# A change to a kernel

A Trainium2 kernel in raw Bass. Each change is traced through the code before it is run; then its result is given, and at the end why.

## The inputs

From the reference program:

~~~python
kernel_name = 'mk_flamingo_gated_d1_seqx_r4_16dc65'
~~~

The reference program's inputs, by name, type and shape:

~~~text
x: float32 [8, 256, 512]
ctx_2048: float32 [8, 256, 512]
mask_SxS2_bc0: bool [256, 256]
mask_BxS2_bk0: bool [8, 256]
g_xattn: float32 [1]
g_ffn: float32 [1]
L0_xattn_Wq: float32 [512, 512]
L0_xattn_bq: float32 [512]
L0_xattn_Wk: float32 [128, 512]
L0_xattn_bk: float32 [128]
L0_xattn_Wv: float32 [128, 512]
L0_xattn_bv: float32 [128]
L0_xattn_Wo: float32 [512, 512]
L0_xattn_bo: float32 [512]
L0_ffn_gate_w: float32 [512, 1536]
L0_ffn_up_w: float32 [512, 1536]
L0_ffn_down_w: float32 [1536, 512]
L0_ffn_gate_scale: float32 [1536]
L0_ffn_up_scale: float32 [1536]
L0_ffn_down_scale: float32 [512]
~~~

## The kernel

This version passes the check below. Parts that the changes do not touch are left out, as marked.

~~~python
import concourse.bass as bass
from concourse import mybir
from contextlib import ExitStack
NB, L, D = 8, 256, 512
H, G, HD = 32, 8, 16
HPG = H // G
F = 1536
P = 128
TT = L // P
KT = D // P
FT = F // P
PAIRS = H // 2
KV = G * HD
SX = 4.0
SWQK = 16.0
SWVO = 256.0
SQK = SX * SWQK
SSC = SQK * SQK * 4.0
SM = 2048.0
SA = 64.0
SF = 64.0
BIG = 1.0e30
STEPS = 32
SUMS_AT = 2
WHEN = {
    ("load_c", 0): -62, ("cT", 0): -60, ("cT", 1): -58, ("k", 0): -56, ("put_k", 0): -55, ("get_k", 0): -31,
    ("load_x", 0): -62, ("stats1", 0): -60, ("power", 0): -59, ("shift1", 0): -59, ("norm1", 0): -51,
    ("xT", 0): -50, ("xT", 1): -44, ("q", 0): -38, ("q", 1): -36, ("put_q", 0): -34, ("get_q", 0): -31,
    ("v", 0): -30, ("pad_row", 0): -30, ("padc", 0): -2,
    ("mrow", 0): -5, ("rows", 0): -4, ("mrow", 1): 11, ("rows", 1): 12,
    ("gather", 0): 19, ("den", 0): 35, ("gather", 1): 35, ("recip", 0): 39, ("load_xb", 0): 18, ("add_bo", 0): 21,
    ("spread", 0): 42, ("split_att", 0): 43, ("spread", 1): 44, ("split_att", 1): 45,
    ("out", 0): 48, ("out", 1): 50, ("power", 1): 51, ("shift2", 0): 51, ("norm2", 0): 53,
    ("x2T", 0): 54, ("x2T", 1): 56,
    **{("gu", c): 59 + 2 * c for c in range(FT)}, **{("fuse", c): 60 + 2 * c for c in range(FT)},
    **{("fsplit", c): 62 + 2 * c for c in range(FT)},
    ("down_a", 0): 83, ("down_b", 0): 85, ("down_a", 1): 87, ("down_b", 1): 89,
    ("add_y", 0): 86, ("store", 0): 87, ("add_y", 1): 90, ("store", 1): 91,
}
ROWS_AT = ((WHEN["mrow", 1] - SUMS_AT) // 4, (WHEN["mrow", 0] + STEPS - SUMS_AT) // 4)
CHAINS = {
    "a": [("cT", 0), ("cT", 1), ("k", 0), ("xT", 0), ("xT", 1), ("q", 0), ("q", 1), ("v", 0)],
    "b": [("spread", 0), ("spread", 1), ("out", 0), ("out", 1), ("x2T", 0), ("x2T", 1)],
    "c": [("gu", c) for c in range(FT)] + [("down", 0), ("down", 1)],
}
A_USES, B_USES, C_USES = (len(chain) for chain in CHAINS.values())
A_HIGH = A_USES - 1
A_PLACE = {piece: n + 1 for n, piece in enumerate(CHAINS["a"])}
BANK = {
    **{piece: 0 for chain in "ab" for piece in CHAINS[chain]},
    **{piece: 1 + n % 2 for n, piece in enumerate(CHAINS["c"])},
}
SETUP = ["Wk", "columns", "Wq0", "Wq1", "Wq2", "Wq3", "Wv", "mask", "Wo0", "Wo1", "Wo2", "Wo3"]
SETUP_AT = {0: (0, 2), 5: (2, 6), 22: (6, 8), 28: (8, 12)}
GATES_AT = 24
RING = 4
def bank_waits(piece, b):
    when = {**WHEN, ("down", 0): WHEN["down_a", 0], ("down", 1): WHEN["down_a", 1]}
    lines, counts = list(when), {}
    for name, chain in CHAINS.items():
        last = []
# ... lines 62 to 71 left out
def past(eng, sem, count):
    if not isinstance(count, int) or count > 0:
        eng.wait_ge(sem, count)
def place(j):
    at = L * (2 * (j % 2) + j // 2)
    return slice(at, at + L)
def there(r, off):
    return not isinstance(r, int) or 0 <= r + off < NB
def xattn_ffn(nc, x, ctx, mask_qk, mask_pad, g_att, g_ffn, Wq, bq, Wk, bk, Wv, bv, Wo, bo,
              gate_w, up_w, down_w, gate_s, up_s, down_s, ident_in, spread_in, out):
    f32, f16, f8, u8 = mybir.dt.float32, mybir.dt.float16, mybir.dt.float8e4, mybir.dt.uint8
    ALU, ACT, AX = mybir.AluOpType, mybir.ActivationFunctionType, mybir.AxisListType
    es = ExitStack()
    with es:
        def sb(name, shape, dt):
            return es.enter_context(nc.sbuf_tensor(name, shape, dt))
        def sem(name):
            return es.enter_context(nc.semaphore(name))
# ... lines 90 to 94 left out
        ident, spread = sb("ident", [P, P], f32), sb("spread", [2 * H, KT, P], f16)
# ... lines 96 to 109 left out
        xin, xn = sb("xin", [P, TT, D], f32), sb("xn", [P, TT, D], f32)
        cin = sb("cin", [P, TT, D], f32)
        xh, xl = sb("xh", [P, KT, L], f16), sb("xl", [P, KT, L], f16)
        ch, cl = sb("ch", [P, KT, L], f16), sb("cl", [P, KT, L], f16)
        qh, ql = sb("qh", [P, KT, L], f16), sb("ql", [P, KT, L], f16)
        kh, kl = sb("kh", [P, L], f16), sb("kl", [P, L], f16)
        qs = [sb(f"qs{i}", [P, PAIRS, L], f16) for i in range(2)]
        ks = [sb(f"ks{i}", [P, G, L], f16) for i in range(2)]
        va = [sb(f"va{i}", [P, TT, G, 32], f32) for i in range(2)]
        mq = [sb(f"mq{i}", [P, TT, L], f32) for i in range(2)]
        padrow = sb("padrow", [P, L], f32)
        padc = [sb(f"padc{i}", [P, TT], f32) for i in range(2)]
        mx, junk = sb("mx", [P, TT, H], f32), sb("junk", [P, 2 * HPG, L], mybir.dt.bfloat16)
        nm_h, nm_l = sb("nm_h", [H // 2, L], f16), sb("nm_l", [H // 2, L], f16)
        ws = sb("ws", [P, 4, HPG, L], f32)
        un = sb("un", [P, G, L], f32)
        att_u, att, den, rden = sb("att_u", [P, KT, L], f32), sb("att", [P, KT, L], f32), sb("den", [H, L], f32), sb("rden", [H, L], f32)
        rd = sb("rd", [2 * H, L], f16)
        at_h, at_l = sb("at_h", [P, KT, L], f16), sb("at_l", [P, KT, L], f16)
        xb, x2n = sb("xb", [P, TT, D], f32), sb("x2n", [P, TT, D], f32)
        x2 = [sb(f"x2_{i}", [P, TT, D], f32) for i in range(2)]
        h2_h, h2_l = sb("h2_h", [P, KT, L], f16), sb("h2_l", [P, KT, L], f16)
        th, ga = sb("th", [P, RING, L], f32), sb("ga", [P, RING, L], f32)
# ... lines 133 to 145 left out
        sc = [es.enter_context(nc.psum_tensor(f"sc{i}", [P, 2 * D], f32)) for i in range(2)]
        av = es.enter_context(nc.psum_tensor("av", [P, D], f32))
        work = [es.enter_context(nc.psum_tensor(f"work{i}", [P, D], f32)) for i in range(3)]
        q_dram = nc.dram_tensor("q_scratch", [2, D, L], f16, kind="Internal").ap()
        k_dram = nc.dram_tensor("k_scratch", [2, KV, L], f16, kind="Internal").ap()
# ... lines 151 to 154 left out
        ld_x, ld_c, ld_xb = sem("ld_x"), sem("ld_c"), sem("ld_xb")
# ... lines 156 to 159 left out
        a_ready, a_high, a_free = sem("a_ready"), sem("a_high"), sem("a_free")
        b_ready, b_free = sem("b_ready"), sem("b_free")
        c_ready, c_free = sem("c_ready"), sem("c_free")
        stats = [sem("stats1"), sem("stats2")]
# ... lines 164 to 166 left out
        shift = [sem("shift1"), sem("shift2")]
        normed = [sem("normed1"), sem("normed2")]
# ... lines 169 to 171 left out
        exp_done, av_ready, un_ready = sem("exp_done"), sem("av_ready"), sem("un_ready")
        mr_ready, mr_high, mr_free, mr_in = sem("mr_ready"), sem("mr_high"), sem("mr_free"), sem("mr_in")
# ... lines 174 to 183 left out
        x_v = x.rearrange("b (t p) f -> b p t f", p=P)
        c_v = ctx.rearrange("b (t p) f -> b p t f", p=P)
# ... lines 186 to 190 left out
        def iterations(eng, steps):
            for r in (-2, -1, 0, 1):
                steps(r, r % 2)
            with eng.Fori(1, 3) as j:
                for odd in (0, 1):
                    steps(2 * j + odd, odd)
            for r in (6, 7, 8, 9):
                steps(r, r % 2)
        def pieces(r, par, step):
            for (name, n), at in WHEN.items():
                if at % STEPS == step and there(r, -(at // STEPS)):
                    yield name, n, r - at // STEPS, (par - at // STEPS) % 2
        def m_unit(r, step):
            u, k = step // 4, step % 4
            if k > 1:
                return None
            off, g = (0, 5 + u) if u < 3 else (1, u - 3)
            return (off, g, k) if there(r, off) else None
        def weight(name):
            if name in ("Wk", "Wv"):
                return (wk_h[:, :, :], wk_l[:, :, :], SWQK) if name == "Wk" else (wv_h[:, :, :], wv_l[:, :, :], SWVO)
            k = int(name[2])
            return (wq_h[:, k, :], wq_l[:, k, :], SWQK) if name[1] == "q" else (wo_h[:, k, :], wo_l[:, k, :], SWVO)
        block = es.enter_context(nc.Block())
        @block.sync
        def _(sp):
            def passed(s, n):
                past(sp, s, n)
                if not isinstance(n, int):
                    sp.sem_inc(sp_passed, 1)
            sp.dma_start(ident[:, :], ident_in).then_inc(ld_ident, 16)
            sp.dma_start(st_k[:, :], Wk).then_inc(ld_wk, 16)
            sp.dma_start(cin[:, :, :], c_v[0]).then_inc(ld_c, 16)
            sp.dma_start(padc_u8[:, :], mask_pad.rearrange("b (t p) -> (b t) p", p=P)).then_inc(ld_cols, 16)
            sp.dma_start(rows_in[row_bq:row_bk, :], bq.rearrange("(t p) -> t p", p=P)).then_inc(ld_cols, 16)
            sp.dma_start(rows_in[row_bk:row_gs, :], bk.rearrange("(t p) -> t p", p=P)).then_inc(ld_cols, 16)
            sp.dma_start(rows_in[row_gs:row_us, :], gate_s.rearrange("(t p) -> t p", p=P)).then_inc(ld_cols, 16)
            sp.dma_start(rows_in[row_us:row_us + FT, :], up_s.rearrange("(t p) -> t p", p=P)).then_inc(ld_cols, 16)
            sp.dma_start(xin[:, :, :], x_v[0]).then_inc(ld_x, 16)
            sp.dma_start(st_q[:, :, :], Wq.rearrange("(t p) i -> p t i", p=P)).then_inc(ld_wq, 16)
            sp.dma_start(st_v[:, :], Wv).then_inc(ld_wv, 16)
# ... lines 232 to 234 left out
            sp.dma_start(tg[:, 1:2], g_ffn.partition_broadcast(P)).then_inc(ld_small, 16)
            sp.dma_start(spread[:, :, :], spread_in).then_inc(ld_small, 16)
            sp.dma_start(tgbo[:, :], bo.partition_broadcast(P)).then_inc(ld_small, 16)
            sp.dma_start(dsb[:, :], down_s.partition_broadcast(P)).then_inc(ld_small, 16)
# ... lines 239 to 242 left out
                sp.sem_inc(stored[t], 16)
            def slab(s):
                sp.wait_ge(f8_done, s - 1)
                dst = st_f[s % 2][:, :]
                if s >= 2 * KT:
                    dst = dst.rearrange("p (c n) -> p c n", c=3)
                sp.dma_start(dst, slabs[s][0]).then_inc(ld_f[s % 2], 16)
            def steps(r, par):
                for step in range(STEPS):
                    if isinstance(r, int) and r == -2 and step == 20:
                        sp.wait_ge(set_ready, 6)
                        sp.dma_start(st_q[:, :, :], Wo.rearrange("(t p) i -> p t i", p=P)).then_inc(ld_wo, 16)
                    for name, n, b, odd in pieces(r, par, step):
                        first = isinstance(b, int) and b == 0
                        if name == "load_x" and not first:
                            passed(normed[0], 2 * b)
                            sp.dma_start(xin[:, :, :], x_v[b]).then_inc(ld_x, 16)
                        if name == "load_c" and not first:
                            passed(a_ready, A_USES * (b - 1) + A_PLACE["cT", 1])
                            sp.dma_start(cin[:, :, :], c_v[b]).then_inc(ld_c, 16)
                        if name == "load_xb":
                            passed(b_free, B_USES * (b - 1) + 4)
                            sp.dma_start(xb[:, :, :], x_v[b]).then_inc(ld_xb, 16)
                        if name == "put_q":
                            passed(a_free, A_USES * b + A_PLACE["q", 1])
# ... lines 268 to 294 left out
                        if name == "rows":
                            passed(mr_free, 2 * b + n + 1)
                            for v, rows in ((0, nm_h), (1, nm_l)):
                                for hf in range(2):
                                    row = 64 * hf + 3 * HD + v
                                    sp.dma_start(qs[odd][row:row + 1, 8 * n:8 * n + 8, :],
                                                 rows[8 * hf:8 * hf + 8, :]).then_inc(mr_in, 16)
                        if name == "den":
                            passed(un_ready, 8 * (b + 1))
# ... lines 304 to 327 left out
        def _(pool):
            def passed(s, n):
                past(pool, s, n)
                if not isinstance(n, int):
                    pool.sem_inc(pool_passed, 1)
# ... lines 333 to 338 left out
            for i in range(2):
                last = pool.memset(ks[i][:, :, :], SM).then_inc(sm_rows, 1)
            pool.wait_ge(consts_pool, 1)
            def power(which, count):
                passed(vareps[which], count)
                pool.tensor_tensor(rs[which][:, :], ve[which][:, :], mhalf[:, :], ALU.pow).then_inc(rstd[which], 1)
            def pad_row(b, p_):
                if isinstance(b, int) and b == 0:
                    pool.wait_ge(ld_rows, 16)
                    pool.wait_ge(masks_f, 2)
                passed(mq_ready, 2 * b)
                pool.tensor_copy(padrow[:, :], padr_u8[:, b, :]).then_inc(mq_sum, 1)
                passed(mq_sum, 2 * b + 1)
                pool.tensor_scalar(padrow[:, :], padrow[:, :], -BIG, None, ALU.mult).then_inc(mq_sum, 1)
                passed(mq_sum, 2 * b + 2)
                passed(m_free, 16 * (b - 1))
                for t in range(TT):
                    pool.tensor_tensor(mq[p_][:, t, :], mask_q[:, t, :], padrow[:, :], ALU.add).then_inc(mq_ready, 1)
            def steps(r, par):
                for step in range(STEPS):
                    for name, n, b, odd in pieces(r, par, step):
                        if name == "pad_row":
                            pad_row(b, odd)
                        if name == "power":
                            power(n, b + 1)
                        if name == "fuse":
                            passed(c_free, C_USES * b + n + 1)
                            passed(fl_ready, FT * b + n + 1)
                            pool.tensor_tensor(ff[:, n % RING, :], ga[:, n % RING, :], up[:, n % RING, :],
                                               ALU.mult).then_inc(ff_done, 1)
                        if name == "fsplit":
                            split_low(b, n)
                        if name == "split_att":
                            passed(at_high, 2 * b + n + 1)
                            pool.tensor_tensor(at_l[:, 2 * n:2 * n + 2, :], att[:, 2 * n:2 * n + 2, :],
                                               at_h[:, 2 * n:2 * n + 2, :], ALU.subtract).then_inc(at_ready, 1)
                        if name == "add_y":
                            passed(c_free, C_USES * b + FT + n + 1)
                            pool.tensor_tensor(yt[:, n, :], yt[:, n, :], x2[odd][:, n, :], ALU.add).then_inc(y_ready, 1)
                        if name == "add_bo":
                            if isinstance(b, int) and b == 0:
                                pool.wait_ge(gates_ready, 1)
                            passed(ld_xb, 16 * (b + 1))
                            for t in range(TT):
                                last = pool.tensor_tensor(xb[:, t, :], xb[:, t, :], tgbo[:, :], ALU.add)
                            last.then_inc(xb_ready, 1)
                        if name == "padc":
                            if isinstance(b, int) and b == 0:
                                pool.wait_ge(columns_ready, 1)
                            passed(t_free, 16 * (b - 1))
                            cols = (padc_all[:, TT * b:TT * b + TT] if isinstance(b, int) else
                                    padc_all[:, bass.ds(TT * b, TT)])
                            pool.tensor_copy(padc[odd][:, :], cols).then_inc(padc_ready, 1)
            def split_low(b, c):
                passed(ff_high, FT * b + c + 1)
                if c == 0:
                    passed(c_ready, C_USES * b)
                pool.tensor_tensor(f_l[:, c, :], ff[:, c % RING, :], f_h[:, c, :], ALU.subtract).then_inc(fl_ready, 1)
            iterations(pool, steps)
        @block.scalar
        def _(act):
            def set_up(first, behind):
                for n in range(first, behind):
                    bank = sc[n % 4 // 2][:, D * (n % 2):D * (n % 2) + D]
                    if SETUP[n][0] == "W":
                        w_h, _, scale = weight(SETUP[n])
                        act.wait_ge(set_ready, n + 1)
                        act.activation(w_h, bank, ACT.Copy, scale=scale).then_inc(set_high, 1)
            def to_f8(s):
                act.wait_ge(ld_f[s % 2], 16 * (s // 2 + 1))
                src = st_f[s % 2][:, :]
                if s >= 2 * KT:
                    src = src.rearrange("p (c n) -> p c n", c=3)
                act.activation(slabs[s][1], src, ACT.Copy, saturate=False).then_inc(f8_done, 1)
            def steps(r, par):
                for step in range(STEPS):
                    u = step // 4
                    if isinstance(r, int) and r == -2 and step in SETUP_AT:
                        set_up(*SETUP_AT[step])
                    if isinstance(r, int) and r == -2 and step == GATES_AT:
                        act.wait_ge(ld_small, 96)
                        act.activation(tg[:, :], tg[:, :], ACT.Tanh).then_inc(tanh_g, 1)
                    if step == SUMS_AT and there(r, -1):
                        sums(r - 1, 7)
                    if step % 4 == SUMS_AT and u and there(r, 0):
                        sums(r, u - 1)
                    for name, n, b, odd in pieces(r, par, step):
                        if name == "norm1":
                            past(act, shift[0], b + 1)
                            past(act, a_ready, A_USES * (b - 1) + A_PLACE["xT", 1])
                            for t in range(TT):
                                act.activation(xn[:, t, :], xin[:, t, :], ACT.Identity, bias=nb_[0][:, t:t + 1],
                                               scale=rs[0][:, t:t + 1]).then_inc(normed[0], 1)
                        if name == "norm2":
                            past(act, shift[1], b + 1)
                            past(act, b_ready, B_USES * (b - 1) + 6)
                            for t in range(TT):
                                act.activation(x2n[:, t, :], x2[odd][:, t, :], ACT.Identity, bias=nb_[1][:, t:t + 1],
                                               scale=rs[1][:, t:t + 1]).then_inc(normed[1], 1)
                        if name == "xT":
                            act.wait_ge(a_ready, A_USES * b + A_PLACE[name, n])
                            act.activation(xh[:, 2 * n:2 * n + 2, :], work[BANK[name, n]][:, :].rearrange("p (k l) -> p k l", k=2), ACT.Copy).then_inc(a_high, 1)
                        if name == "q":
                            act.wait_ge(a_ready, A_USES * b + A_PLACE[name, n])
                            past(act, q_out, 32 * b)
                            act.activation(qh[:, 2 * n, :], work[BANK[name, n]][:, 0:L], ACT.Identity, bias=bq_c[:, 2 * n:2 * n + 1])
                            act.activation(qh[:, 2 * n + 1, :], work[BANK[name, n]][:, L:2 * L], ACT.Identity,
                                           bias=bq_c[:, 2 * n + 1:2 * n + 2]).then_inc(a_high, 1)
                        if name == "cT":
                            act.wait_ge(a_ready, A_USES * b + A_PLACE[name, n])
                            act.activation(ch[:, 2 * n:2 * n + 2, :], work[BANK[name, n]][:, :].rearrange("p (k l) -> p k l", k=2), ACT.Copy,
                                           scale=SX).then_inc(a_high, 1)
                        if name == "k":
                            if isinstance(b, int) and b == 0:
                                act.wait_ge(set_free, 2)
                            act.wait_ge(a_ready, A_USES * b + A_PLACE[name, n])
                            past(act, k_out, 32 * b)
                            act.activation(kh[:, :], work[BANK[name, n]][:, 0:L], ACT.Identity, bias=bk_c[:, :]).then_inc(a_high, 1)
                        if name == "mrow":
                            act.wait_ge(mr_ready, 2 * b + n + 1)
                            past(act, mr_in, 64 * (2 * b + n))
                            act.activation(nm_h[:, :], av[0:H // 2, 0:L], ACT.Copy, scale=-1.0 / SM).then_inc(mr_high, 1)
                        if name == "split_att":
                            act.wait_ge(b_free, B_USES * b + n + 1)
                            past(act, b_ready, B_USES * (b - 1) + 4)
                            act.activation(at_h[:, 2 * n:2 * n + 2, :], att[:, 2 * n:2 * n + 2, :], ACT.Copy).then_inc(at_high, 1)
                        if name == "x2T":
                            act.wait_ge(b_ready, B_USES * b + n + 5)
                            past(act, c_ready, C_USES * (b - 1) + FT)
                            act.activation(h2_h[:, 2 * n:2 * n + 2, :], work[BANK[name, n]][:, :].rearrange("p (k l) -> p k l", k=2), ACT.Copy).then_inc(x2_high, 1)
                        if name == "gu":
                            act.wait_ge(c_ready, C_USES * b + n + 1)
                            act.wait_ge(ff_done, FT * b + n + 1)
                            act.activation(up[:, n % RING, :], work[BANK[name, n]][:, L:2 * L], ACT.Copy,
                                           scale=fuse_s[:, n:n + 1])
                            act.activation(th[:, n % RING, :], work[BANK[name, n]][:, 0:L], ACT.Tanh,
                                           scale=tanh_s[:, n:n + 1]).then_inc(tanh_done, 1)
                        if name == "fsplit":
                            split_high(b, n)
                    if step % 4 > 1 and there(r, 0):
                        n = 16 * r + 2 * u + step % 4 - 1
                        act.wait_ge(t_free, n)
                        unit = 2 * (u % 2) + step % 4 - 2
                        act.activation(ws[:, unit, :, :], ws[:, unit, :, :], ACT.Exp, scale=1.0 / SSC).then_inc(exp_done, 1)
                    if isinstance(r, int) and (r == -1 or r == 0 and step < 16) and step % 4 == 3:
                        s = step // 4 + (0 if r == -1 else 8)
                        if s < len(slabs):
                            to_f8(s)
            def split_high(b, c):
                act.wait_ge(ff_done, RING + FT * b + c + 1)
                if c == 0:
                    past(act, c_ready, C_USES * b)
                act.activation(f_h[:, c, :], ff[:, c % RING, :], ACT.Copy).then_inc(ff_high, 1)
            def sums(b, g):
                act.wait_ge(av_ready, 8 * b + g + 1)
                past(act, att_in[g // 4], 128 * b)
                past(act, den_in, 64 * b)
                act.activation(un[:, g, :], av[:, 0:L], ACT.Copy).then_inc(un_ready, 1)
            iterations(act, steps)
        @block.vector
        def _(dve):
            def passed(s, n):
                past(dve, s, n)
                if not isinstance(n, int):
                    dve.sem_inc(dve_passed, 1)
            def gates():
                dve.wait_ge(tanh_g, 1)
                dve.tensor_scalar(tgbo[:, :], tgbo[:, :], tg[:, 0:1], None, ALU.mult)
                dve.tensor_scalar(tgo[:, :], tg[:, 0:1], 1.0 / (SWVO * SA), None, ALU.mult)
                dve.tensor_scalar(dsb[:, :], dsb[:, :], tg[:, 1:2], 1.0 / SF, ALU.mult, ALU.mult).then_inc(gates_ready, 1)
# ... lines 509 to 532 left out
            dve.wait_ge(ld_cols, 80)
            dve.tensor_copy(rows_in[0:NB * TT, :], padc_u8[:, :]).then_inc(rows_f, 1)
            def tile_stats(which, b, t, src):
                dve.bn_stats(bst[which][:, t, :], src[:, t, :]).then_inc(stats[which], 1)
            def piece(name, n, b, odd):
# ... lines 538 to 542 left out
                if name in ("shift1", "shift2"):
                    i = int(name[-1]) - 1
                    dve.wait_ge(rstd[i], b + 1)
                    dve.scalar_tensor_tensor(out=nb_[i][:, :], in0=mv[i][:, :, 0], scalar=-1.0, in1=rs[i][:, :],
                                             op0=ALU.mult, op1=ALU.mult).then_inc(shift[i], 1)
                if name == "xT":
                    dve.wait_ge(a_high, A_HIGH * b + A_PLACE[name, n])
                    dve.tensor_tensor(xl[:, 2 * n:2 * n + 2, :], work[BANK[name, n]][:, :].rearrange("p (k l) -> p k l", k=2),
                                      xh[:, 2 * n:2 * n + 2, :], ALU.subtract).then_inc(a_free, 1)
                if name == "q":
                    dve.wait_ge(a_high, A_HIGH * b + A_PLACE[name, n])
                    dve.scalar_tensor_tensor(out=ql[:, 2 * n, :], in0=work[BANK[name, n]][:, 0:L], scalar=bq_c[:, 2 * n:2 * n + 1],
                                             in1=qh[:, 2 * n, :], op0=ALU.add, op1=ALU.subtract)
                    dve.scalar_tensor_tensor(out=ql[:, 2 * n + 1, :], in0=work[BANK[name, n]][:, L:2 * L], scalar=bq_c[:, 2 * n + 1:2 * n + 2],
                                             in1=qh[:, 2 * n + 1, :], op0=ALU.add, op1=ALU.subtract).then_inc(a_free, 1)
                if name == "cT":
                    dve.wait_ge(a_high, A_HIGH * b + A_PLACE[name, n])
                    dve.scalar_tensor_tensor(out=cl[:, 2 * n:2 * n + 2, :], in0=work[BANK[name, n]][:, :].rearrange("p (k l) -> p k l", k=2),
                                             scalar=SX, in1=ch[:, 2 * n:2 * n + 2, :], op0=ALU.mult,
                                             op1=ALU.subtract).then_inc(a_free, 1)
                if name == "k":
                    dve.wait_ge(a_high, A_HIGH * b + A_PLACE[name, n])
                    dve.scalar_tensor_tensor(out=kl[:, :], in0=work[BANK[name, n]][:, 0:L], scalar=bk_c[:, :],
                                             in1=kh[:, :], op0=ALU.add, op1=ALU.subtract).then_inc(a_free, 1)
                if name == "v":
                    dve.wait_ge(a_ready, A_USES * b + A_PLACE[name, n])
                    if isinstance(b, int) and b < 2:
                        dve.wait_ge(consts_pool, 1)
                    past(dve, av_ready, 8 * (b - 1))
                    for t in range(TT):
                        last = dve.scalar_tensor_tensor(
                            out=va[odd][:, t, :, 0:HD],
                            in0=work[BANK[name, n]][:, KV * t:KV * (t + 1)].rearrange("p (g d) -> p g d", d=HD),
                            scalar=1.0 / (SX * SWVO), in1=bv_b[:, :].rearrange("p (g d) -> p g d", d=HD),
                            op0=ALU.mult, op1=ALU.add)
                    last.then_inc(a_free, 1)
                if name == "mrow":
                    dve.wait_ge(mr_high, 2 * b + n + 1)
                    dve.scalar_tensor_tensor(out=nm_l[:, :], in0=av[0:H // 2, 0:L], scalar=-1.0 / SM, in1=nm_h[:, :],
                                             op0=ALU.mult, op1=ALU.subtract).then_inc(mr_free, 1)
                if name == "recip":
                    dve.wait_ge(den_in, 64 * (b + 1))
                    dve.reciprocal(rden[:, :], den[:, :]).then_inc(recip_done, 1)
                    dve.wait_ge(recip_done, b + 1)
                    past(dve, b_ready, B_USES * (b - 1) + 2)
                    dve.tensor_scalar(rd[0:H, :], rden[:, :], SA, None, ALU.mult).then_inc(rd_high, 1)
                    dve.wait_ge(rd_high, b + 1)
                    dve.scalar_tensor_tensor(out=rd[H:2 * H, :], in0=rden[:, :], scalar=SA, in1=rd[0:H, :], op0=ALU.mult,
                                             op1=ALU.subtract).then_inc(rd_ready, 1)
                if name == "spread":
                    dve.wait_ge(b_ready, B_USES * b + n + 1)
                    dve.wait_ge(att_in[n], 128 * (b + 1))
                    dve.tensor_tensor(att[:, 2 * n:2 * n + 2, :], work[BANK[name, n]][:, :].rearrange("p (k l) -> p k l", k=2),
                                      att_u[:, 2 * n:2 * n + 2, :], ALU.mult).then_inc(b_free, 1)
                if name == "out":
                    dve.wait_ge(b_ready, B_USES * b + n + 3)
                    dve.wait_ge(xb_ready, b + 1)
                    past(dve, y_ready, 2 * (b - 1))
                    dve.scalar_tensor_tensor(out=x2[odd][:, n, :], in0=work[BANK[name, n]][:, :], scalar=tgo[:, :], in1=xb[:, n, :],
                                             op0=ALU.mult, op1=ALU.add).then_inc(b_free, 1)
                    dve.wait_ge(b_free, B_USES * b + n + 3)
                    tile_stats(1, b, n, x2[odd])
                    if n == 1:
                        variance(1, b)
                if name == "x2T":
                    dve.wait_ge(x2_high, 2 * b + n + 1)
                    dve.tensor_tensor(h2_l[:, 2 * n:2 * n + 2, :], work[BANK[name, n]][:, :].rearrange("p (k l) -> p k l", k=2),
                                      h2_h[:, 2 * n:2 * n + 2, :], ALU.subtract).then_inc(b_free, 1)
                if name == "gu":
                    dve.wait_ge(tanh_done, FT * b + n + 1)
                    dve.wait_ge(ff_done, FT * b + n + 1)
                    dve.scalar_tensor_tensor(out=ga[:, n % RING, :], in0=th[:, n % RING, :], scalar=1.0,
                                             in1=work[BANK[name, n]][:, 0:L], op0=ALU.add,
                                             op1=ALU.mult).then_inc(c_free, 1)
                if name == "down_b":
                    dve.wait_ge(c_ready, C_USES * b + FT + n + 1)
                    dve.wait_ge(stored[n], 16 * (b + 1))
                    dve.tensor_tensor(yt[:, n, :], work[BANK["down", n]][:, :], dsb[:, :], ALU.mult).then_inc(c_free, 1)
            def variance(which, b):
                passed(stats[which], 2 * (b + 1))
                for t in range(TT):
                    last = dve.bn_aggr(mv[which][:, t, :], bst[which][:, t, :])
                last.then_inc(bnagg[which], 1)
                dve.wait_ge(bnagg[which], b + 1)
                dve.tensor_scalar(ve[which][:, :], mv[which][:, :, 1], 1e-5, 1.0 / (SX * SX), ALU.add,
                                  ALU.mult).then_inc(vareps[which], 1)
            def steps(r, par):
                for step in range(STEPS):
                    u, k = step // 4, step % 4
                    unit = m_unit(r, step)
                    if unit is not None:
                        off, g, t = unit
                        b, p_ = r + off, (par if off == 0 else 1 - par)
                        past(dve, mq_ready, 2 * (b + 1))
                        past(dve, m_free, 16 * b + 2 * g + t - 1)
                        passed(m_ready, 16 * b + 2 * g + t + 1)
                        for j in range(HPG):
                            pair, hf = 2 * g + j // 2, j % 2
                            col = 16 * (g // 4) + 8 * hf + pair % 8
                            last = dve.tensor_tensor_reduce(junk[:, HPG * t + j, :], sc[k][:, place(j)], mq[p_][:, t, :], 1.0,
                                                            -3.4e38, ALU.add, ALU.max, mx[:, t, col:col + 1])
                        last.then_inc(m_free, 1)
                    if k > 1 and there(r, 0):
                        kt = k - 2
                        past(dve, padc_ready, r + 1)
                        dve.wait_ge(t_ready, 16 * r + 2 * u + kt + 1)
                        past(dve, av_ready, 8 * r + u - 1)
                        dve.scalar_tensor_tensor(
                            out=ws[:, 2 * (u % 2) + kt, :, :], in0=sc[kt][:, :].rearrange("p (j l) -> p j l", j=HPG),
                            scalar=padc[par][:, kt:kt + 1], in1=mask_k[:, kt:kt + 1, :].broadcast_to([P, HPG, L]),
                            op0=ALU.add, op1=ALU.add).then_inc(t_free, 1)
                    late = pieces(r, par, step - 1) if step else pieces(r - 1, 1 - par, STEPS - 1)
                    for name, n, b, odd in late:
                        piece(name, n, b, odd)
                    if isinstance(r, int) and r == -2:
                        if step == 14:
                            dve.wait_ge(ld_mask, 16)
                            dve.tensor_copy(mask_f[:, :, :], mask_u8[:, :, :]).then_inc(masks_f, 1)
                            dve.wait_ge(masks_f, 1)
                        if step in SETUP_AT:
                            set_up(*SETUP_AT[step])
                        if step == GATES_AT:
                            gates()
            iterations(dve, steps)
        @block.tensor
        def _(pe):
            mm = pe.matmul
            THREE = lambda wh, wl, dh, dl: ((wh, dh), (wh, dl), (wl, dh))
# ... lines 671 to 698 left out
            def work_bank(piece, b):
                for chain, count in bank_waits(piece, b).items():
                    past(pe, {"a": a_free, "b": b_free, "c": c_free}[chain], count)
                return work[BANK[piece]]
            def maxima(b, g, t, p_, k):
                if g == 0 and t == 0:
                    pe.wait_ge(qs_in, 96 * (b + 1))
                    pe.wait_ge(ks_in, 96 * (b + 1))
                    if isinstance(b, int) and b == 0:
                        pe.wait_ge(set_free, len(SETUP))
                past(pe, m_free, 16 * b + 2 * g - 1 + t)
                past(pe, t_free, 16 * (b - 1) + 2 * (g + 2) + t + 1 if g < 6 else 16 * b + 2 * (g - 6) + t + 1)
                for j in range(HPG):
                    pair, at = 2 * g + j // 2, 64 * (j % 2)
                    last = mm(sc[k][:, place(j)], qs[p_][at:at + 3 * HD, pair, t * P:(t + 1) * P],
                              ks[p_][at:at + 3 * HD, g, :], start=True, stop=True)
                last.then_inc(m_ready, 1)
            def scores(b, g, kt, p_):
                if g in (0, 4) and kt == 0:
                    pe.wait_ge(mr_in, 64 * (2 * b + g // 4 + 1))
                past(pe, t_free, 16 * b + 2 * g + kt - 1)
                done = 16 * b + 2 * (g + 5) + kt + 1
                past(pe, m_free, min(done, 16 * NB) if isinstance(done, int) else done)
                for j in range(HPG):
                    pair, at = 2 * g + j // 2, 64 * (j % 2)
                    last = mm(sc[kt][:, place(j)], ks[p_][at:at + 3 * HD + 2, g, kt * P:(kt + 1) * P],
                              qs[p_][at:at + 3 * HD + 2, pair, :], start=True, stop=True)
                last.then_inc(t_ready, 1)
            def weighted(b, g, p_):
                pe.wait_ge(exp_done, 16 * b + 2 * g + 2)
                past(pe, un_ready, 8 * b + g)
                rows = 2 * b + (1 if g < ROWS_AT[0] else 2 if g < ROWS_AT[1] else 3)
                past(pe, mr_free, min(rows, 2 * NB) if isinstance(rows, int) else rows)
                for kt in range(TT):
                    for j in range(HPG):
                        last = mm(av[32 * j:32 * (j + 1), 0:L], va[p_][:, kt, g, :],
                                  ws[:, 2 * (g % 2) + kt, 2 * (j % 2) + j // 2, :],
                                  start=kt == 0, stop=kt == TT - 1)
                last.then_inc(av_ready, 1)
            def piece(name, n, b):
                if name == "xT":
                    if n == 0:
                        pe.wait_ge(normed[0], 2 * (b + 1))
                    bank = work_bank((name, n), b)
                    for i in range(2):
                        for t in range(TT):
                            last = pe.transpose(bank[:, L * i + P * t:L * i + P * (t + 1)],
                                                xn[:, t, (2 * n + i) * P:(2 * n + i + 1) * P], ident[:, :])
                    last.then_inc(a_ready, 1)
                if name == "q":
                    if isinstance(b, int) and b == 0 and n == 0:
                        pe.wait_ge(set_free, 6)
                    bank = work_bank((name, n), b)
                    for i in range(2):
                        cols = slice((2 * n + i) * P, (2 * n + i + 1) * P)
                        for k in range(KT):
                            for s, (w, d) in enumerate(THREE(wq_h, wq_l, xh, xl)):
                                last = mm(bank[:, L * i:L * (i + 1)], w[:, k, cols], d[:, k, :], start=k == 0 and s == 0,
                                          stop=k == KT - 1 and s == 2)
                    last.then_inc(a_ready, 1)
                if name == "cT":
                    if n == 0:
                        pe.wait_ge(ld_c, 16 * (b + 1))
                    bank = work_bank((name, n), b)
                    for i in range(2):
                        for t in range(TT):
                            last = pe.transpose(bank[:, L * i + P * t:L * i + P * (t + 1)],
                                                cin[:, t, (2 * n + i) * P:(2 * n + i + 1) * P], ident[:, :])
                    last.then_inc(a_ready, 1)
                if name == "k":
                    if isinstance(b, int) and b == 0:
                        pe.wait_ge(set_free, 1)
                    bank = work_bank((name, n), b)
                    for k in range(KT):
                        for s, (w, d) in enumerate(THREE(wk_h, wk_l, ch, cl)):
                            last = mm(bank[:, 0:L], w[:, k, :], d[:, k, :], start=k == 0 and s == 0,
                                      stop=k == KT - 1 and s == 2)
                    last.then_inc(a_ready, 1)
                if name == "v":
                    if isinstance(b, int) and b == 0:
                        pe.wait_ge(set_free, 7)
                    bank = work_bank((name, n), b)
                    for t in range(TT):
                        for k in range(KT):
                            for s, (w, d) in enumerate(THREE(wv_h, wv_l, ch, cl)):
                                last = mm(bank[:, KV * t:KV * (t + 1)], d[:, k, t * P:(t + 1) * P], w[:, k, :],
                                          start=k == 0 and s == 0, stop=k == KT - 1 and s == 2)
                    last.then_inc(a_ready, 1)
                if name == "mrow":
                    pe.wait_ge(m_free, 16 * b + 8 * (n + 1))
# ... lines 789 to 808 left out
                if name == "x2T":
                    if n == 0:
                        pe.wait_ge(normed[1], 2 * (b + 1))
                    bank = work_bank((name, n), b)
                    for i in range(2):
# ... lines 814 to 831 left out
                if name in ("down_a", "down_b"):
                    half = name == "down_b"
                    bank = work[BANK["down", n]] if half else work_bank(("down", n), b)
                    if n == 0:
                        pe.wait_ge(fl_ready, RING + FT * b + (FT if half else FT // 2))
                    if not isinstance(b, int):
                        pe.sem_inc(pe_passed, 1)
# ... lines 839 to 844 left out
            def steps(r, par):
                for step in range(STEPS):
                    u, k = step // 4, step % 4
                    if isinstance(r, int) and r == -2 and step in SETUP_AT:
                        set_up(*SETUP_AT[step])
                    unit = m_unit(r, step)
                    if unit is not None:
                        off, g, t = unit
                        maxima(r + off, g, t, par if off == 0 else 1 - par, k)
                    if k > 1 and there(r, 0):
                        scores(r, u, k - 2, par)
                    if step == SUMS_AT and there(r, -1):
                        weighted(r - 1, 7, 1 - par)
                    if k == SUMS_AT and u and there(r, 0):
                        weighted(r, u - 1, par)
                    for name, n, b, odd in pieces(r, par, step):
                        piece(name, n, b)
            iterations(pe, steps)
_INS = ["x", "ctx_2048", "mask_SxS2_bc0", "mask_BxS2_bk0", "g_xattn", "g_ffn", "L0_xattn_Wq", "L0_xattn_bq",
        "L0_xattn_Wk", "L0_xattn_bk", "L0_xattn_Wv", "L0_xattn_bv", "L0_xattn_Wo", "L0_xattn_bo", "L0_ffn_gate_w",
        "L0_ffn_up_w", "L0_ffn_down_w", "L0_ffn_gate_scale", "L0_ffn_up_scale", "L0_ffn_down_scale"]
def kernel(**inputs):
    import numpy as np
    import concourse.bacc as bacc
# ... lines 869 to 871 left out
    to = np.zeros((2, H, KT, P), np.float16)
# ... lines 873 to 877 left out
    for name in _INS + list(consts):
# ... lines 879 to 882 left out
        args.append(nc.dram_tensor(f"in_{name}", a.shape, mybir.dt.from_np(a.dtype), kind="ExternalInput").ap())
    args.append(nc.dram_tensor("out_x", (NB, L, D), mybir.dt.float32, kind="ExternalOutput").ap())
# ... lines 885 to 888 left out
~~~

## The check

Each version is built for the chip and then run in the instruction-level simulator with its race detector on. The run must end, and the outputs must be finite and agree with the reference within bounds. A version can fail by a data race, a semaphore race, a deadlock, NaN or inf, wrong values, a read of memory that it has not written, or a refusal by the build. The simulator fills memory that was never written with NaN and refuses most reads of bytes that still belong to an earlier tile.

## Change 1, to the kernel above

~~~diff
--- before.py
+++ after.py
@@ -21,23 +21,20 @@
 SF = 64.0
 BIG = 1.0e30
 STEPS = 32
-SUMS_AT = 2
+SUMS_AT = (1, 2)
 WHEN = {
-    ("load_c", 0): -62, ("cT", 0): -60, ("cT", 1): -58, ("k", 0): -56, ("put_k", 0): -55, ("get_k", 0): -31,
-    ("load_x", 0): -62, ("stats1", 0): -60, ("power", 0): -59, ("shift1", 0): -59, ("norm1", 0): -51,
+    ("load_c", 0): -64, ("load_x", 0): -64, ("cT", 0): -60, ("cT", 1): -59, ("k", 0): -56, ("put_k", 0): -55,
+    ("get_k", 0): -31, ("stats1", 0): -60, ("power", 0): -59, ("shift1", 0): -59, ("norm1", 0): -51,
     ("xT", 0): -50, ("xT", 1): -44, ("q", 0): -38, ("q", 1): -36, ("put_q", 0): -34, ("get_q", 0): -31,
-    ("v", 0): -30, ("pad_row", 0): -30, ("padc", 0): -2,
-    ("mrow", 0): -5, ("rows", 0): -4, ("mrow", 1): 11, ("rows", 1): 12,
-    ("gather", 0): 19, ("den", 0): 35, ("gather", 1): 35, ("recip", 0): 39, ("load_xb", 0): 18, ("add_bo", 0): 21,
-    ("spread", 0): 42, ("split_att", 0): 43, ("spread", 1): 44, ("split_att", 1): 45,
-    ("out", 0): 48, ("out", 1): 50, ("power", 1): 51, ("shift2", 0): 51, ("norm2", 0): 53,
-    ("x2T", 0): 54, ("x2T", 1): 56,
-    **{("gu", c): 59 + 2 * c for c in range(FT)}, **{("fuse", c): 60 + 2 * c for c in range(FT)},
-    **{("fsplit", c): 62 + 2 * c for c in range(FT)},
-    ("down_a", 0): 83, ("down_b", 0): 85, ("down_a", 1): 87, ("down_b", 1): 89,
-    ("add_y", 0): 86, ("store", 0): 87, ("add_y", 1): 90, ("store", 1): 91,
+    ("v", 0): -30, ("pad_row", 0): -30, ("padc", 0): -2, ("mrow", 0): -5, ("rows", 0): -4, ("mrow", 1): 11,
+    ("rows", 1): 12, ("gather", 0): 19, ("den", 0): 35, ("gather", 1): 35, ("recip", 0): 38, ("load_xb", 0): 18,
+    ("add_bo", 0): 21, ("spread", 0): 42, ("split_att", 0): 43, ("spread", 1): 44, ("split_att", 1): 45,
+    ("out", 0): 48, ("out", 1): 50, ("power", 1): 51, ("shift2", 0): 51, ("norm2", 0): 53, ("x2T", 0): 54,
+    ("x2T", 1): 56, **{("gu", c): 59 + 2 * c for c in range(FT)}, **{("fuse", c): 60 + 2 * c for c in range(FT)},
+    **{("fsplit", c): 62 + 2 * c for c in range(FT)}, ("down_a", 0): 83, ("down_b", 0): 87, ("down_a", 1): 85,
+    ("down_b", 1): 89, ("add_y", 0): 88, ("store", 0): 89, ("add_y", 1): 90, ("store", 1): 91,
 }
-ROWS_AT = ((WHEN["mrow", 1] - SUMS_AT) // 4, (WHEN["mrow", 0] + STEPS - SUMS_AT) // 4)
+ROWS_AT = ((WHEN["mrow", 1] - SUMS_AT[1]) // 4, (WHEN["mrow", 0] + STEPS - SUMS_AT[1]) // 4)
 CHAINS = {
     "a": [("cT", 0), ("cT", 1), ("k", 0), ("xT", 0), ("xT", 1), ("q", 0), ("q", 1), ("v", 0)],
     "b": [("spread", 0), ("spread", 1), ("out", 0), ("out", 1), ("x2T", 0), ("x2T", 1)],
@@ -49,6 +46,7 @@
 BANK = {
     **{piece: 0 for chain in "ab" for piece in CHAINS[chain]},
     **{piece: 1 + n % 2 for n, piece in enumerate(CHAINS["c"])},
+    ("cT", 1): 1,
 }
 SETUP = ["Wk", "columns", "Wq0", "Wq1", "Wq2", "Wq3", "Wv", "mask", "Wo0", "Wo1", "Wo2", "Wo3"]
 SETUP_AT = {0: (0, 2), 5: (2, 6), 22: (6, 8), 28: (8, 12)}
@@ -120,6 +118,7 @@
         padrow = sb("padrow", [P, L], f32)
         padc = [sb(f"padc{i}", [P, TT], f32) for i in range(2)]
         mx, junk = sb("mx", [P, TT, H], f32), sb("junk", [P, 2 * HPG, L], mybir.dt.bfloat16)
+        nm = sb("nm", [H // 2, L], f32)
         nm_h, nm_l = sb("nm_h", [H // 2, L], f16), sb("nm_l", [H // 2, L], f16)
         ws = sb("ws", [P, 4, HPG, L], f32)
         un = sb("un", [P, G, L], f32)
@@ -249,11 +248,16 @@
                 sp.dma_start(dst, slabs[s][0]).then_inc(ld_f[s % 2], 16)
             def steps(r, par):
                 for step in range(STEPS):
+                    if isinstance(r, int) and r == -2 and step == 8:
+                        sp.wait_ge(a_ready, A_PLACE["cT", 1])
+                        sp.dma_start(cin[:, :, :], c_v[1]).then_inc(ld_c, 16)
                     if isinstance(r, int) and r == -2 and step == 20:
+                        sp.wait_ge(normed[0], 2)
+                        sp.dma_start(xin[:, :, :], x_v[1]).then_inc(ld_x, 16)
                         sp.wait_ge(set_ready, 6)
                         sp.dma_start(st_q[:, :, :], Wo.rearrange("(t p) i -> p t i", p=P)).then_inc(ld_wo, 16)
                     for name, n, b, odd in pieces(r, par, step):
-                        first = isinstance(b, int) and b == 0
+                        first = isinstance(b, int) and b < 2
                         if name == "load_x" and not first:
                             passed(normed[0], 2 * b)
                             sp.dma_start(xin[:, :, :], x_v[b]).then_inc(ld_x, 16)
@@ -368,6 +372,9 @@
                                                ALU.mult).then_inc(ff_done, 1)
                         if name == "fsplit":
                             split_low(b, n)
+                        if name == "mrow":
+                            passed(mr_high, 2 * b + n + 1)
+                            pool.tensor_tensor(nm_l[:, :], nm[:, :], nm_h[:, :], ALU.subtract).then_inc(mr_free, 1)
                         if name == "split_att":
                             passed(at_high, 2 * b + n + 1)
                             pool.tensor_tensor(at_l[:, 2 * n:2 * n + 2, :], att[:, 2 * n:2 * n + 2, :],
@@ -418,9 +425,9 @@
                     if isinstance(r, int) and r == -2 and step == GATES_AT:
                         act.wait_ge(ld_small, 96)
                         act.activation(tg[:, :], tg[:, :], ACT.Tanh).then_inc(tanh_g, 1)
-                    if step == SUMS_AT and there(r, -1):
+                    if step == SUMS_AT[1] and there(r, -1):
                         sums(r - 1, 7)
-                    if step % 4 == SUMS_AT and u and there(r, 0):
+                    if step % 4 == SUMS_AT[1] and u and there(r, 0):
                         sums(r, u - 1)
                     for name, n, b, odd in pieces(r, par, step):
                         if name == "norm1":
@@ -457,6 +464,7 @@
                         if name == "mrow":
                             act.wait_ge(mr_ready, 2 * b + n + 1)
                             past(act, mr_in, 64 * (2 * b + n))
+                            act.activation(nm[:, :], av[0:H // 2, 0:L], ACT.Copy, scale=-1.0 / SM)
                             act.activation(nm_h[:, :], av[0:H // 2, 0:L], ACT.Copy, scale=-1.0 / SM).then_inc(mr_high, 1)
                         if name == "split_att":
                             act.wait_ge(b_free, B_USES * b + n + 1)
@@ -576,10 +584,6 @@
                             scalar=1.0 / (SX * SWVO), in1=bv_b[:, :].rearrange("p (g d) -> p g d", d=HD),
                             op0=ALU.mult, op1=ALU.add)
                     last.then_inc(a_free, 1)
-                if name == "mrow":
-                    dve.wait_ge(mr_high, 2 * b + n + 1)
-                    dve.scalar_tensor_tensor(out=nm_l[:, :], in0=av[0:H // 2, 0:L], scalar=-1.0 / SM, in1=nm_h[:, :],
-                                             op0=ALU.mult, op1=ALU.subtract).then_inc(mr_free, 1)
                 if name == "recip":
                     dve.wait_ge(den_in, 64 * (b + 1))
                     dve.reciprocal(rden[:, :], den[:, :]).then_inc(recip_done, 1)
@@ -724,17 +728,17 @@
                     last = mm(sc[kt][:, place(j)], ks[p_][at:at + 3 * HD + 2, g, kt * P:(kt + 1) * P],
                               qs[p_][at:at + 3 * HD + 2, pair, :], start=True, stop=True)
                 last.then_inc(t_ready, 1)
-            def weighted(b, g, p_):
-                pe.wait_ge(exp_done, 16 * b + 2 * g + 2)
-                past(pe, un_ready, 8 * b + g)
-                rows = 2 * b + (1 if g < ROWS_AT[0] else 2 if g < ROWS_AT[1] else 3)
-                past(pe, mr_free, min(rows, 2 * NB) if isinstance(rows, int) else rows)
-                for kt in range(TT):
-                    for j in range(HPG):
-                        last = mm(av[32 * j:32 * (j + 1), 0:L], va[p_][:, kt, g, :],
-                                  ws[:, 2 * (g % 2) + kt, 2 * (j % 2) + j // 2, :],
-                                  start=kt == 0, stop=kt == TT - 1)
-                last.then_inc(av_ready, 1)
+            def weighted(b, g, kt, p_):
+                pe.wait_ge(exp_done, 16 * b + 2 * g + kt + 1)
+                if kt == 0:
+                    past(pe, un_ready, 8 * b + g)
+                    rows = 2 * b + (1 if g < ROWS_AT[0] else 2 if g < ROWS_AT[1] else 3)
+                    past(pe, mr_high, min(rows, 2 * NB) if isinstance(rows, int) else rows)
+                for j in range(HPG):
+                    last = mm(av[32 * j:32 * (j + 1), 0:L], va[p_][:, kt, g, :],
+                              ws[:, 2 * (g % 2) + kt, 2 * (j % 2) + j // 2, :], start=kt == 0, stop=kt == TT - 1)
+                if kt == TT - 1:
+                    last.then_inc(av_ready, 1)
             def piece(name, n, b):
                 if name == "xT":
                     if n == 0:
@@ -748,6 +752,7 @@
                 if name == "q":
                     if isinstance(b, int) and b == 0 and n == 0:
                         pe.wait_ge(set_free, 6)
+                    pe.wait_ge(a_free, A_USES * b + A_PLACE["xT", 1])
                     bank = work_bank((name, n), b)
                     for i in range(2):
                         cols = slice((2 * n + i) * P, (2 * n + i + 1) * P)
@@ -768,6 +773,7 @@
                 if name == "k":
                     if isinstance(b, int) and b == 0:
                         pe.wait_ge(set_free, 1)
+                    pe.wait_ge(a_free, A_USES * b + A_PLACE["cT", 1])
                     bank = work_bank((name, n), b)
                     for k in range(KT):
                         for s, (w, d) in enumerate(THREE(wk_h, wk_l, ch, cl)):
@@ -853,10 +859,10 @@
                         maxima(r + off, g, t, par if off == 0 else 1 - par, k)
                     if k > 1 and there(r, 0):
                         scores(r, u, k - 2, par)
-                    if step == SUMS_AT and there(r, -1):
-                        weighted(r - 1, 7, 1 - par)
-                    if k == SUMS_AT and u and there(r, 0):
-                        weighted(r, u - 1, par)
+                    if k in SUMS_AT and u == 0 and there(r, -1):
+                        weighted(r - 1, 7, SUMS_AT.index(k), 1 - par)
+                    if k in SUMS_AT and u > 0 and there(r, 0):
+                        weighted(r, u - 1, SUMS_AT.index(k), par)
                     for name, n, b, odd in pieces(r, par, step):
                         piece(name, n, b)
             iterations(pe, steps)
~~~

### Trace

1. The diff, hunk by hunk.
- Schedule: `SUMS_AT = (1, 2)`; loads at -64, `("cT", 1)` at -59, `recip` at 38, down order a0, a1, b0, b1 at 83, 85, 87, 89, `add_y`/`store` 0 at 88/89.
- `ROWS_AT` uses `SUMS_AT[1]`.
- `BANK["cT", 1] = 1`, so `work1`.
- New SBUF tile `nm` [16, 256] f32.
- SP: batch 1 of `cin`/`xin` loaded at r=-2 steps 8 and 20; `first` covers b < 2.
- Pool takes `mrow` (`nm_l`, `mr_free`); ACT also writes `nm`; DVE `mrow` is removed.
- PE: `weighted` split by kt, waiting on `mr_high`; added `a_free` waits in `q` and `k`.

2. Loads. At r=-2 step 0 b is 0, and at r=-1 it is 1; both are skipped. Batch 0 comes from the opening DMAs. Batch 1 of `cin` waits `a_ready` 2, after both transposes of `cin`; PE had waited `ld_c` 16 for those, so the second increment starts from a settled 16. Batch 1 of `xin` waits `normed[0]` 2, that is, both activations that read `xin`; these follow `shift1`, hence the statistics. At r=0, b=2 waits `normed[0]` 4 and `a_ready` 8+2. In the loop r=2..5 gives b=4..7. Each batch is loaded exactly once. Can SP stall? `norm1` of batch 0 stands at step 13 and `cT` at steps 4 and 5, with their operands in the opening DMAs. SP's stops at 8 and 20 depend only on earlier steps.

3. `nm`. ACT runs `act.activation(nm...)` and then `act.activation(nm_h...).then_inc(mr_high, 1)`; ScalarE is a strict FIFO by the Trainium skill's TensorE page, and the first carries no increment, the form that `qh` also has. Pool waits `mr_high` 2b+n+1 and then reads both, so `nm` is written before its first read. Can ACT overwrite `nm` under the previous Pool read? ACT waits `mr_in` 64*(2b+n); the four row DMAs (4*16) of the previous half were issued after `mr_free` 2b+n, which is Pool's completion. That covers `nm`, `nm_h` and `nm_l`. For b=0, n=0 no earlier user exists.
The Pool operands are all SBUF, start at partition 0, and mix f32 and f16 as `split_att` does; no PSUM reaches Pool. Value: f32 scaled maximum minus its f16 rounding, the same quantity as before.

4. Pool's queue position. `mrow` 0 is at step 27, `mrow` 1 at step 11. At step 11 Pool waits on ACT step 11, which waits PE step 11, whose `m_free` 16b+16 comes from g=7 units at steps 8 and 9. At step 11 `mrow` precedes `split_att` 0 in `WHEN`. `rows` at 12 and 28 feed `scores` of g=4 at step 18 and of g=0 at step 2 of the next trip. No backward edge appears.

5. The removed DVE block took `dve.wait_ge(mr_high, ...)` with it. Did that protect `mx`, which PE's `mrow` reads (its body is partly left out)? Batch b+1's g=0 writes columns 0 to 15 from step 12 of r=b, after `mrow` 1 of b at step 11. The write sits behind `passed(m_ready, 16 * b + 2 * g + t + 1)`, whose matmuls are issued on PE after `mrow`. The Trainium skill's TensorE page states that matmuls start and end in program order, and that a PE transpose is a matmul. The columns of g=4 are rewritten from step 28, long after step 11. So `m_ready` replaces the lost edge.

6. `weighted`. g=u-1 runs kt 0 at step 4u+1 and kt 1 at 4u+2. Exp of (g, 0) and (g, 1) are at steps 4u-2 and 4u-1, with counts 16b+2g+1 and 16b+2g+2; both match `n + 1` for `n = 16 * r + 2 * u + step % 4 - 1` less one, since exp at g, kt is increment number 16b+2g+kt+1.
Does anything touch `av` between the halves? `mrow` falls at steps 11 and 27, where k=3; the halves occupy k=1 and 2. Pieces use `work`, and the maxima and scores use `sc`. The four j outputs lie in four quadrants, so each start clears only its own quadrant, as the PSUM page of the Trainium skill gives it.
`ROWS_AT` = (9//4, 25//4) = (2, 6). g=1 runs at 9, 10 before `mrow` 1; g=2 at 13, 14 after it; g=5 at 25, 26; g=6 at 29, 30. The counts 1, 2, 3 fit the first halves as well.
`mr_high` instead of `mr_free`: `av` is now read only by ACT, and `mr_high` fires after the second of its two reads. The DVE reader is gone, so the weaker wait suffices. At r=8, steps 1 and 2 finish batch 7's g=7.
`ws` reuse: DVE waits `av_ready` 8r+u-1, still incremented at kt 1 only.

7. `cT` 1 in bank 1. It runs at step 5 for b=r+2. On that bank `gu` 4 runs at step 3 and `gu` 6 at step 7, both for batch r-2. The waits are formed by `bank_waits`, partly left out; the printed part iterates every chain, and a/b sharing of bank 0 already crosses chains. Needed: `cT` 1 after `c_free` of `gu` 4 (DVE step 4), `gu` 6 after `a_free` of `cT` 1 (DVE step 6). Both lie in earlier steps, so no cycle.
With `cT` 1 off bank 0, would `k` read `cl` too early? Bank 0's previous user is now only `cT` 0. The added `pe.wait_ge(a_free, A_USES * b + A_PLACE["cT", 1])` demands 8b+2, DVE's increment after the second half of `cl`; `ch` is ordered by ACT before it. In `q`, 8b+5 covers `xl`. Chain order still holds: v at step 2 precedes the next `cT` 0 at step 4.

8. Down projections. Order a0, a1, b0, b1 alternates banks 1 and 2 at steps 19, 21, 23, 25. No other piece sits on them: `gu` 11 is at step 17, `gu` 0 at 27, `cT` 1 at 5. The `fl_ready` waits are under `n == 0`: a0 waits for half and covers a1; b0 waits for all 12 and covers b1. `fsplit` 11 is at 84, before 87. DVE's `down_b` 0 comes at its step 24; `add_y` 0 at Pool's step 24 waits `c_free` FT+1, then `store` 0 at 25. The lines that increment `c_ready` are left out.

9. `recip` at step 6: DVE reaches it in step 7, `den` was issued at SP step 3, and `den_in` 64*(b+1) still guards it. `nm` adds 1 KiB per partition; several allocations are left out, so a total cannot be formed.

10. Weighing. No printed line yields a race, a cycle or a wrong value. The riskiest new access is PE's `k` reading `cl` after the bank move, closed by the added `a_free` wait of 8b+2; next is the `mx` rewrite, closed by `m_ready`. What remains uncertain is the unseen `bank_waits` and the space total. The forecast is a pass.

Verdict before the run: it passes the check (chance of passing: 84 in 100).

### Result

The version passed the check.

## Why change 1 passed

A near version read memory that it had not written, or went out of bounds:

~~~text
RuntimeError: Attempt to read data for sbuf tensor cl (id: 44) accessed memory that's uninitialized
~~~

From that version to this one (the hunks that bear on the fault; 2 others are left out):

~~~diff
--- before.py
+++ after.py
@@ -36,5 +47,5 @@
     **{piece: 0 for chain in "ab" for piece in CHAINS[chain]},
     **{piece: 1 + n % 2 for n, piece in enumerate(CHAINS["c"])},
-    ('k', 0): 2,
+    ("cT", 1): 1,
 }
 SETUP = ["Wk", "columns", "Wq0", "Wq1", "Wq2", "Wq3", "Wv", "mask", "Wo0", "Wo1", "Wo2", "Wo3"]
@@ -762,4 +774,5 @@
                     if isinstance(b, int) and b == 0:
                         pe.wait_ge(set_free, 1)
+                    pe.wait_ge(a_free, A_USES * b + A_PLACE["cT", 1])
                     bank = work_bank((name, n), b)
                     for k in range(KT):
~~~

The place most likely to break is `k`, whose matmuls read `ch` and `cl` through `THREE(wk_h, wk_l, ch, cl)`. DVE writes the second half of `cl` in `cT` 1 and raises `a_free` to 8b+2.

In the first kernel every "a" piece lay in bank 0. The wait for the bank that `cT` 1 had used therefore also ordered `k` after those writes (`bank_waits` is partly left out). Once `k` and `cT` 1 use different banks, that cover goes.

The near version shows it. `('k', 0): 2` put `k` alone in bank 2, shared only with "c" pieces, and its `k` block had no `a_free` wait. The message names `cl` as uninitialized. The reading piece is not named. Of the two printed readers of `cl`, `k` and `v`, only `k` left bank 0 and only `k` gained the wait in the repair, so the fault lies in `k`; memory never written points to batch 0. A gap in schedule steps between `cT` 1 and `k` gives no order between engines (the near version's `WHEN` is not printed).

Here `("cT", 1): 1` splits the pair again, but `pe.wait_ge(a_free, A_USES * b + A_PLACE["cT", 1])` states the data dependency itself: 2 for batch 0. The write of `ch` comes earlier, because DVE's step waits on `a_high`. The deciding rule, that an operand needs a wait that covers its producer on another engine, directly or through a chain of waits as for `ch`, comes from the code and the message, and agrees with the Trainium skill's overview of unsynchronized engines.

The trace in hindsight. The forecast was right. Step 7 decided it: it asked whether `k` would read `cl` too early after the bank move, and closed that with the added wait of 8b+2, the line whose absence goes with the near version's failure. One detail is false: in step 5, g=0 does not write columns 0 to 15; by `col` it writes 0, 1, 8 and 9, and groups 0 to 3 together fill 0 to 15. The argument there stands, since every such write sits behind `m_ready`. Recounted: `A_PLACE` gives 2 for `cT` 1 and 5 for `xT` 1; `ROWS_AT` is (2, 6); four row DMAs add 64 to `mr_in`.

Step 7's sharing of bank 1 between `cT` 1 and the `gu` pieces rested on the partly left-out `bank_waits`, step 8 on unseen `c_ready` lines, and step 9 could form no space total. The pass settles these three for the simulated build; it settles nothing about the chip, which was not run.

To carry over. When a change moves a piece to another PSUM bank, check whether the old bank wait also ordered its SBUF operands after their producer, and look for an explicit wait on that producer in its place.
